# A change to a kernel

A Trainium2 kernel in raw Bass for eight cores. Each change is traced through the code before it is run; then its result is given, and at the end why.

## The inputs

From the reference program:

~~~python
kernel_name = 'mk_seq_preln_d2_jaxref_r8_445b5a'
~~~

The reference program's inputs, by name, type and shape, before any split over the cores:

~~~text
L0_attn_x: float32 [2, 2048, 128]
L0_attn_w_qkv: float32 [128, 384]
L0_attn_w_proj: float32 [128, 128]
L0_attn_b_proj: float32 [128]
L0_ffn_w_gate: float32 [352, 128]
L0_ffn_w_up: float32 [352, 128]
L0_ffn_w_down: float32 [128, 352]
L1_attn_la_wqs: float32 [16, 128, 64]
L1_attn_la_wks: float32 [16, 128, 64]
L1_attn_la_wvs: float32 [16, 128, 64]
L1_attn_la_pw: float32 [1024, 128]
L1_attn_la_pb: float32 [128]
L1_attn_la_g: float32 [128]
L1_attn_la_b: float32 [128]
L1_attn_lf_w1: float32 [128, 512]
L1_attn_lf_b1: float32 [512]
L1_attn_lf_w2: float32 [512, 128]
L1_attn_lf_b2: float32 [128]
L1_attn_lf_g: float32 [128]
L1_attn_lf_b: float32 [128]
L1_attn_sa_wqs: float32 [16, 128, 64]
L1_attn_sa_wks: float32 [16, 128, 64]
L1_attn_sa_wvs: float32 [16, 128, 64]
L1_attn_sa_pw: float32 [1024, 128]
L1_attn_sa_pb: float32 [128]
L1_attn_sa_g: float32 [128]
L1_attn_sa_b: float32 [128]
L1_attn_pf_w1: float32 [128, 512]
L1_attn_pf_b1: float32 [512]
L1_attn_pf_w2: float32 [512, 128]
L1_attn_pf_b2: float32 [128]
L1_attn_pf_g: float32 [128]
L1_attn_pf_b: float32 [128]
L1_ffn_Wqkv: float32 [6, 128, 3072]
L1_ffn_q_scale: float32 [6, 64]
L1_ffn_k_scale: float32 [6, 64]
L1_ffn_Wo: float32 [6, 1024, 128]
L1_ffn_ln_g: float32 [6, 128]
L1_ffn_ln_b: float32 [6, 128]
L1_ffn_W1: float32 [6, 128, 682]
L1_ffn_b1: float32 [6, 682]
L1_ffn_W2: float32 [6, 341, 128]
L1_ffn_b2: float32 [6, 128]
~~~

## The kernel

This version passes the check below. Parts that the changes do not touch are left out, as marked.

~~~python
from contextlib import ExitStack
import concourse.bass as bass
from concourse import mybir
from concourse.alu_op_type import AluOpType as ALU
import numpy as np
F32 = mybir.dt.float32
BF16 = mybir.dt.bfloat16
ACT = mybir.ActivationFunctionType
AX = mybir.AxisListType
P = 128
D = 128
BATCH, SEQ = 2, 2048
NCORES = 8
CPB = NCORES // BATCH
NT = SEQ // P
NTB = NT
CH = 4
NC = NT // CH
CW = CH * P
EPS = 1e-5
W32 = 32
NWIN = SEQ // W32
NTD = 6
# ... lines 24 to 28 left out
H0, HD0 = 16, 8
NPART = 3
PAIRS = ((0, 0), (0, 1), (1, 0), (1, 1), (0, 2), (2, 0))
HALF = 64
MROW = 32
HPG = 4
NG0 = H0 // HPG
QC = 512
H, HD = 16, 64
# ... lines 38 to 56 left out
class Kit:
# ... lines 58 to 61 left out
    def sb(self, name, shape, dt=F32):
        return self.ctx.enter_context(self.nc.sbuf_tensor(self.tag + name, shape, dt))
    def ps(self, name, shape, dt=F32):
        return self.ctx.enter_context(self.nc.psum_tensor(self.tag + name, shape, dt))
    def sem(self, name):
        self.sems.append(self.nc.alloc_semaphore(name=self.tag + name))
        return self.sems[-1]
# ... lines 69 to 77 left out
    for to, src in moves:
# ... lines 79 to 83 left out
        stored, loaded = k.sem("stored"), k.sem("loaded")
# ... lines 85 to 94 left out
        eps = k.sb("eps", [P, 1])
# ... lines 96 to 130 left out
def window_pass(nc, R, w, const, prefetch):
    W = W32
# ... lines 133 to 144 left out
        pS = k.ps("pS", [P, 2, 512])
# ... lines 146 to 163 left out
                nc.tensor.transpose(x_bank, R[:, t, :], const["ident"][:, :]).then_inc(x_T, 1)
# ... lines 165 to 173 left out
            def scores(t, r):
                if r == 0:
                    pe.wait_ge(t_sb, upto(t, 4))
                    pe.wait_ge(shifted, upto(t - 1))
                    pe.wait_ge(x_s, upto(min(t + 2, NT - 1)))
                    pe.wait_ge(y_sb, upto(t - 2))
                for i in range(HP):
                    for q in range(WPT):
                        lo = W * q
                        last = nc.tensor.matmul(pS[lo:lo + W, r, i * W:(i + 1) * W], qT[64 * r:64 * r + 64, i, lo:lo + W],
                                                kT[64 * r:64 * r + 64, i, lo:lo + W], start=True, stop=True,
                                                skip_group_check=True)
                if r == 1:
                    last.then_inc(scored, 1)
# ... lines 188 to 303 left out
def moments(nc, dve, st, mv, src, n=CH):
# ... lines 305 to 308 left out
        last = nc.vector.bn_aggr(mv[:, i, :], st[:, i, :])
    return last
def normalise(nc, dve, out, src, mv, sd, rs, n=CH):
# ... lines 312 to 314 left out
        last = nc.vector.tensor_scalar(out[:, i, :], src[:, i, :], mv[:, i, 0:1], rs[:, i:i + 1],
                                       ALU.subtract, ALU.mult)
    return last
def relu_pass(nc, tag, R, w, const, prefetch=(), n_chunks=NC, ch=CH, plain=None):
    AHEAD = min(3, n_chunks)
    NJ = F1 // P
    with ExitStack() as ctx:
# ... lines 322 to 334 left out
        py = k.ps("py", [P, CW])
# ... lines 336 to 357 left out
        def _(pe):
            def step(c, p):
                one = has(c - 1, n_chunks)
# ... lines 361 to 370 left out
                        last = nc.tensor.transpose(pa[:, i * P:(i + 1) * P], x1[:, c % (AHEAD + 1), i, :], const["ident"][:, :])
# ... lines 372 to 382 left out
        def _(act):
# ... lines 384 to 389 left out
            def step(c, p):
# ... lines 391 to 453 left out
def split_qkv_pass(nc, R, x, Vc, scratch, stacks, w, const, moves, fp4):
    with ExitStack() as ctx:
# ... lines 456 to 460 left out
        rest = k.sb("rest", [P, 2, CW])
        parts = k.sb("parts", [P, 2, 2, NPART, CW], BF16)
# ... lines 463 to 468 left out
        qk_ps, high, middle, split = k.sem("qk_ps"), k.sem("high"), k.sem("middle"), k.sem("split")
# ... lines 470 to 476 left out
        def first_stacks(half, r):
            cols = slice(half * SEQ // 2, (half + 1) * SEQ // 2)
            q = of_parity(scratch["q"][:, 0:HPG * HD0, cols], r)
            k2 = scratch["k"][0:HPG, :, cols].rearrange("(jj r) (a d) t -> r a d jj t", r=2, d=HD0)[r]
            lo, late = HALF * r, HALF * r + MROW + NPART
            places = [("q", q, (0, 0, 1, 1), (0, 2)), ("k", k2, (0, 1, 0, 1), (2, 0))]
            moves = []
            for name, parts_of, low, high in places:
                rows = [lo + HD0 * i for i in range(4)] + [late, late + HD0]
# ... lines 486 to 491 left out
        def _(pe):
# ... lines 493 to 496 left out
                    last = nc.tensor.transpose(pa[:, i * P:(i + 1) * P], xn[:, i, :], const["ident"][:, :])
# ... lines 498 to 501 left out
            for c in range(NC):
                pe.wait_ge(n_T, upto(c))
                pe.wait_ge(split, upto(c - 2))
# ... lines 505 to 516 left out
        def _(act):
            def first(c):
                act.wait_ge(momented, upto(c))
                nc.scalar.activation(sd[:, :], mv[:, :, 1], ACT.Sqrt, bias=const["eps"][:, 0:1]).then_inc(rooted, 1)
                act.wait_ge(n_ps, upto(c))
                act.wait_ge(v_ps, upto(c - 2))
                nc.scalar.copy(xnT[:, c % 2, :], pa[:, :]).then_inc(n_T, 1)
# ... lines 524 to 526 left out
            for c in range(NC):
                act.wait_ge(qk_ps, upto(c))
                act.wait_ge(written[c % 2], upto(c // 2 - 1, NW))
                nc.scalar.copy(parts[:, c % 2, :, 0, :], pqk[:, c % 2, :, :]).then_inc(high, 1)
# ... lines 531 to 538 left out
                if c == NC // 2:
                    for earlier in range(c):
                        parts_landed(act, earlier)
                    for to, src in first_stacks(0, 1):
                        act.dma_start(to, src).then_inc(odd_stacked, 16)
            for c in range(NC // 2, NC):
                parts_landed(act, c)
            for to, src in first_stacks(1, 1):
                act.dma_start(to, src).then_inc(odd_stacked, 16)
            act.wait_ge(fp4_in, 16 * len(fp4.moves))
# ... lines 549 to 551 left out
        def _(dve):
            nc.vector.memset(const["eps"][:, :], EPS).then_inc(eps_set, 1)
            nc.vector.memset(Vc[:, :, :, :, :], 1.0).then_inc(ones, 1)
            def norm(c):
                src = R[:, c * CH:(c + 1) * CH, :]
                dve.wait_ge(x_in[c], 16)
                moments(nc, dve, st, mv, src).then_inc(momented, 1)
                dve.wait_ge(rooted, upto(c))
                dve.wait_ge(n_ps, upto(c - 1))
                normalise(nc, dve, xn, src, mv, sd, rs).then_inc(n_sb, 1)
                dve.drain()
            norm(0)
            for c in range(NC):
# ... lines 565 to 567 left out
                dve.wait_ge(high, upto(c))
# ... lines 569 to 572 left out
                nc.vector.tensor_tensor(out=parts[:, p, :, 2, :], in0=rest[:, :, :], in1=parts[:, p, :, 1, :],
                                        op=ALU.subtract).then_inc(split, 1)
                dve.drain()
        @block.gpsimd
        def _(pool):
# ... lines 578 to 581 left out
            nc.gpsimd.memset(stacks["none"][:, :].bitcast(F32), 0.0)
            for lo in (MROW, HALF + MROW):
                pool.drain()
                nc.gpsimd.memset(stacks["q"][lo:lo + NPART].bitcast(F32), 0.0)
                pool.drain()
                nc.gpsimd.memset(stacks["k"][lo:lo + NPART].bitcast(F32), two_ones)
        @block.sync
        def _(sp):
            def load(c):
                tiles = slice(c * CH, (c + 1) * CH)
                sp.dma_start(R[:, tiles, :], x[c * CW:(c + 1) * CW, :].rearrange("(t p) f -> p t f", p=P)).then_inc(x_in[c], 16)
            load(0)
            sp.dma_start(const["ident"][:, :], const["ident_d"]).then_inc(ident_in, 16)
# ... lines 595 to 601 stand in the diff
            for to, src in fp4.moves:
                sp.dma_start(to, src).then_inc(fp4_in, 16)
            for c in range(NC):
                sp.wait_ge(split, upto(c))
                cols = slice(c * CW, (c + 1) * CW)
                sp.dma_start(scratch["q"][:, :, cols].rearrange("a p t -> p a t"),
                             parts[:, c % 2, 0, :, :]).then_inc(written[c % 2], 16)
                for a in range(NPART):
                    sp.dma_start(scratch["k"][:, a * HD0:(a + 1) * HD0, cols],
                                 parts[:, c % 2, 1, a, :]).then_inc(written[c % 2], 16)
                if c == NC // 2:
                    for earlier in range(c):
                        parts_landed(sp, earlier)
                    for to, src in first_stacks(0, 0):
                        sp.dma_start(to, src).then_inc(even_stacked, 16)
            for c in range(NC // 2, NC):
                parts_landed(sp, c)
            for to, src in first_stacks(1, 0):
                sp.dma_start(to, src).then_inc(even_stacked, 16)
            sp.wait_ge(rest_in, 16 * len(others))
            sp.wait_ge(even_stacked, 16 * 2 * len(first_stacks(0, 0)))
            sp.wait_ge(odd_stacked, 16 * 2 * len(first_stacks(0, 1)))
def full_attention_pass(nc, Vc, AO, scratch, stacks, const, fp4):
    qst, kst, vst = stacks["q"], stacks["k"], stacks["v"]
# ... lines 626 to 639 stand in the diff
        pS = k.ps("pS", [P, 4, 512])
# ... lines 641 to 781 stand in the diff
                bank_free(use)
                for qt in range(NQT):
# ... lines 784 to 873 stand in the diff
                dve.drain()
                o = bank(use).rearrange("p (a d) -> p a d", d=32)
                nc.vector.reciprocal(rs[:, :].unsqueeze(2), o[:, :, HD0:HD0 + 1])
                dve.drain()
                nc.vector.tensor_tensor(out=AO[:, n, :, :], in0=o[:, :, 0:HD0],
                                        in1=bcast(rs[:, :], HD0), op=ALU.mult).then_inc(o_out, 1)
            def round_weights():
                fp4_levels(nc, dve, fp4.ws[:, :, :], fp4.ax[:, :, :], fp4.n, fp4.buf, halved, lambda: None)
                dve.wait_ge(signed, 1)
                nc.vector.tensor_tensor(out=fp4.ws[:, :, :], in0=fp4.buf["lev"][:, :, :], in1=fp4.sg[:, :, :], op=ALU.mult)
# ... lines 884 to 889 stand in the diff
                    output(use)
def head_output_pass(nc, AO, R, w, const):
    NQ, NQT = SEQ // QC, QC // P
    with ExitStack() as ctx:
        k = Kit(nc, ctx, "ho_")
        at = k.sb("at", [P, 2, CH, D])
        aT = k.sb("aT", [P, 2, CW])
        pa, py = k.ps("pa", [P, 2, CW]), k.ps("py", [P, 2, CW])
# ... lines 898 to 905 left out
                    last = nc.tensor.transpose(pa[:, c % 2, i * P:(i + 1) * P], at[:, c % 2, i, :], const["ident"][:, :])
# ... lines 907 to 918 left out
        def _(act):
            def gather(c):
                act.wait_ge(a_ps, upto(c - 2))
                for g in range(NG0):
                    src = AO[:, g * NQ + c, :, :].rearrange("p (t j) d -> p t (j d)", j=HPG)
# ... lines 924 to 926 left out
            for c in range(NC):
# ... lines 928 to 931 left out
                nc.scalar.copy(aT[:, c % 2, :], pa[:, c % 2, :]).then_inc(a_T, 1)
        @block.vector
        def _(dve):
# ... lines 935 to 937 left out
            for c in range(NC):
                r4 = R[:, c * CH:(c + 1) * CH, :]
                dve.wait_ge(y_ps, upto(c))
                nc.vector.tensor_tensor(out=r4, in0=r4, in1=py[:, c % 2, :].rearrange("p (a n) -> p a n", n=D),
                                        op=ALU.add).then_inc(y_in, 1)
# ... lines 943 to 954 left out
        self.moves = [(self.ws[0:m, o + j * nbx:o + (j + 1) * nbx, :].rearrange("p a b -> p (a b)"), src[j * P:j * P + m, :])
                      for o, src in ((0, a["L0_ffn_w_gate"]), (3 * nbx, a["L0_ffn_w_up"]))
                      for j, m in enumerate(F_CHUNKS)]
# ... lines 958 to 961 left out
    nc.vector.tensor_reduce(bm, x, AX.X, ALU.max, apply_absolute_value=True)
# ... lines 963 to 982 left out
def fp4_pass(nc, R, fp4, const, prefetch=()):
    NBX, NBH = D // FB, F0 // FB
    FCH, ws = F_CHUNKS, fp4.ws
    with ExitStack() as ctx:
# ... lines 987 to 1007 left out
        py = k.ps("py", [P, CW])
# ... lines 1009 to 1033 left out
        def _(pe):
            def turn(c, i):
                pe.wait_ge(t_sb, upto(c, CH, i - 2 - CH + 1))
                for j, m in enumerate(FCH):
                    last = nc.tensor.transpose(pt[0:m, i % 2, j * P:(j + 1) * P], hq[:, i, j * P:j * P + m],
                                               const["ident"][:, :])
                last.then_inc(t_ps, 1)
# ... lines 1041 to 1048 left out
            def gates(c, tiles):
                pe.wait_ge(x_T, upto(c))
                for i in tiles:
                    first = c * CH + i < 2
# ... lines 1053 to 1067 left out
            for n, (m, of) in enumerate(weight_parts):
                if n >= 2:
                    pe.wait_ge(w_sb, n - 1)
                rows = of.shape[0]
                nc.tensor.transpose(pt[0:m, n % 2, 0:rows], of, const["ident"][0:rows, 0:rows]).then_inc(w_ps, 1)
# ... lines 1073 to 1087 left out
                        last = nc.tensor.transpose(pa[:, i * P:(i + 1) * P], xq[:, i, :], const["ident"][:, :])
                    last.then_inc(x_ps, 1)
        @block.scalar
        def _(act):
# ... lines 1092 to 1109 left out
            for c in range(NC + 2):
                now, one = has(c, NC), has(c - 1, NC)
# ... lines 1112 to 1146 left out
        def _(pool):
            def step(c, p):
# ... lines 1149 to 1157 left out
        def _(dve):
# ... lines 1159 to 1169 left out
            def step(c, p):
                if c >= 2 and has(c - 1, NC):
                    gated(c - 1, (0, 1))
                if has(c, NC):
                    src = R[:, c * CH:(c + 1) * CH, :]
# ... lines 1175 to 1206 left out
def row(a, n=P):
    return a.unsqueeze(0).broadcast_to([P, n])
def global_attention_stage(nc, X, fp4, a, scratch, const):
    with ExitStack() as ctx:
        k = Kit(nc, ctx, "A_")
        w = {"qkv": k.sb("qkv", [P, 3 * D]), "proj": k.sb("proj", [P, D]), "bias": k.sb("bias", [P, D])}
        AO = k.sb("AO", [P, NT, H0, HD0])
        Vc = k.sb("Vc", [P, NG0, NTB, HPG, HD0 + 1])
        moves = {"qkv": a["L0_attn_w_qkv"],
                 "others": [(w["proj"][:, :], a["L0_attn_w_proj"]), (w["bias"][:, :], row(a["L0_attn_b_proj"]))]}
        stacks = {"q": k.sb("qst", [P, 2, HPG // 2, SEQ], BF16), "k": k.sb("kst", [P, 2, HPG // 2, SEQ], BF16),
                  "v": k.sb("vst", [P, 2, NTB, HPG, 32]), "none": k.sb("none", [NPART, SEQ], BF16)}
# ... lines 1219 to 1247 left out
def across_pass(nc, E, Q, w, const, prefetch):
    NS, G = NT // 2, 4
    W = NWIN
# ... lines 1251 to 1263 left out
        pS = k.ps("pS", [P, 2, 512])
# ... lines 1265 to 1284 left out
                    last = nc.tensor.transpose(pt[:, X_BANK, i * P:(i + 1) * P], src, const["ident"][:, :])
# ... lines 1286 to 1300 left out
            def scores(s, r):
                if r == 0:
                    pe.wait_ge(t_sb, upto(s, NF))
                    pe.wait_ge(shifted, upto(s - 1))
                for i in range(HP):
                    for g in range(G):
                        last = nc.tensor.matmul(
                            pS[W32 * g:W32 * g + W32, r, i * W:(i + 1) * W], qT[64 * r:64 * r + 64, i, W32 * g:W32 * g + W32],
                            kT[64 * r:64 * r + 64, g // 2, i, W * (g % 2):W * (g % 2) + W], start=True, stop=True,
                            skip_group_check=True)
                if r == 1:
                    last.then_inc(scored, 1)
# ... lines 1313 to 1445 left out
        window_pass(nc, E, weights.w, const, prefetch=weights.feed("la", "lf") + prefetch)
# ... lines 1447 to 1449 left out
        across_pass(nc, E, Q, weights.w, const, prefetch=weights.feed("sa", "pf"))
# ... lines 1451 to 1473 left out
        moves = [(self.w1[:, :], a["L1_ffn_W1"][l]),
                 (self.w2[:, 0:2, :], w2[0:2 * P, :].rearrange("(c p) n -> p c n", p=P)),
                 (self.w2[0:JW2[2], 2, :], w2[2 * P:F2, :]),
                 (self.w2[ONE_ROW:ONE_ROW + 1, 2, :], a["L1_ffn_b2"][l:l + 1]),
                 (self.g[:, :], a["L1_ffn_ln_g"][l].unsqueeze(1)), (self.b[:, :], a["L1_ffn_ln_b"][l].unsqueeze(1))]
# ... lines 1479 to 1490 left out
def rotary_stage(nc, R, sets, tab, const):
# ... lines 1492 to 1497 left out
    W, SCALE = 2 * W32, 8.0
    with ExitStack() as ctx:
# ... lines 1500 to 1525 left out
        pS = k.ps("pS", [P, 2, 512])
# ... lines 1527 to 1534 left out
        s_ps, momented, ln_inverted, n_sb = k.sem("s_ps"), k.sem("momented"), k.sem("ln_inverted"), k.sem("n_sb")
# ... lines 1536 to 1540 left out
        turn = [("normed", 4), ("c0", 1), ("c1", 1), ("c2", 1), ("out", 3), ("c3", 1), ("down", 4), ("shift", 3), ("x", -1)]
        place = {use: i for i, (use, _) in enumerate(turn)}
# ... lines 1543 to 1545 left out
        def bank(use, t):
            return pt[:, slot(use, t) % 2, :]
# ... lines 1548 to 1589 left out
        def _(pe):
# ... lines 1591 to 1613 left out
            def scores(t, r):
                if r == 0:
                    pe.wait_ge(t_sb, upto(t, 4))
                    pe.wait_ge(k_next, upto(t - 1))
                    pe.wait_ge(shifted, upto(t - 1))
                    if has(t - 3, n_items):
                        pe.wait_ge(h_sb, upto(t - 3, NJ2))
                    for half in range(2):
                        rows = slice(64 * half, 64 * half + 64)
                        nc.tensor.matmul(pS[:, half, :], tab["spread"][rows, :],
                                         tab["mask"][rows, tile[t]:tile[t] + 1, :].broadcast_to([64, HP, W]),
                                         start=True, stop=False, skip_group_check=True)
                for i in range(HP):
                    for q in range(WPT):
                        lo = W32 * q
                        last = nc.tensor.matmul(
                            pS[lo:lo + W32, r, i * W:(i + 1) * W], qT[64 * r:64 * r + 64, i, lo:lo + W32],
                            kT[64 * r:64 * r + 64, t % 2, i, lo:lo + W], start=False, stop=True, skip_group_check=True)
                if r == 1:
                    last.then_inc(scored, 1)
# ... lines 1634 to 1667 left out
                nc.tensor.matmul(o[:, 0:64], const["ident"][:, :], mid[:, t % 4, 0:64], start=True, stop=True)
# ... lines 1669 to 1695 left out
            for t in range(n_items + 4):
                now, one, two, three, four = (has(t - i, n_items) for i in range(5))
# ... lines 1698 to 1736 left out
        def _(act):
# ... lines 1738 to 1742 left out
            def features(t, c):
# ... lines 1744 to 1746 left out
                src = bank(f"c{c}", t).rearrange("p (a n) -> p a n", n=P)
# ... lines 1748 to 1773 left out
            def exps(t):
                act.wait_ge(shifted, upto(t))
                act.wait_ge(scaled, upto(t - 1))
                nc.scalar.activation(pr[:, :], z[:, :], ACT.Exp, scale=SCALE).then_inc(exped, 1)
            def output(t):
# ... lines 1779 to 1782 left out
            def next_keys(t):
                act.wait_ge(t_sb, upto(t, 4))
                nc.scalar.activation(kT[:, (t + 1) % 2, :, 0:W32], kT[:, t % 2, :, P:P + W32], ACT.Copy,
                                     scale=tab["kfac"][:, 0:1]).then_inc(k_next, 1)
# ... lines 1787 to 1802 left out
            for t in range(n_items + 4):
                now, one, two, three, four = (has(t - i, n_items) for i in range(5))
# ... lines 1805 to 1841 left out
        def _(dve):
# ... lines 1843 to 1854 left out
            def rotate(t, c):
# ... lines 1856 to 1861 left out
                src = pj[:, c % 2, :].rearrange("p (h d) -> p h d", d=HD)
# ... lines 1863 to 1911 left out
            def fed(t):
                dve.wait_ge(f_ps, upto(t))
                nc.vector.tensor_tensor(out=R[:, tile[t], :], in0=mid[:, t % 4, :],
                                        in1=bank("down", t)[:, 0:D], op=ALU.add).then_inc(f_sb, 1)
            def row_moments(t):
                dve.wait_ge(s_ps, upto(t))
# ... lines 1918 to 1920 left out
            for t in range(-1, n_items + 4):
                now, one, two, three, four = (has(t - i, n_items) for i in range(5))
# ... lines 1923 to 1953 left out
        def _(pool):
# ... lines 1955 to 1991 left out
            for t in range(n_items + 2):
# ... lines 1993 to 2008 left out
                pool.wait_ge(added, upto(t, 4))
                pool.wait_ge(t_ps, upto(t - 1, 4))
                for c in range(4):
                    nc.gpsimd.tensor_tensor(
                        out=qn[:, c, :].rearrange("p (h d) -> p h d", d=HD),
                        in0=qc[:, c, :].rearrange("p (h d) -> p h d", d=HD),
# ... lines 2015 to 2028 stand in the diff
        tables = rotary_tables(rk)
        rotary = [RotaryWeights(nc, Kit(nc, ctx, f"D_{i}_"), a) for i in range(2)]
        Y = k.sb("Y", [P, NT, D])
        with ExitStack() as stage:
            window = WindowWeights(Kit(nc, stage, "C_"), a)
            fp4_pass(nc, X, fp4, const,
                     prefetch=window.attention("la", W32))
            add_norm_pass(nc, "n1_", X, Y, NT, False)
            window_stage(nc, Y, window, order, const,
                         table_moves(tables, a) + rotary[0].projections(0) + rotary[0].output(0) + rotary[0].feed(0))
        add_norm_pass(nc, "n2_", X, Y, NTD, True)
        rotary_stage(nc, Y, rotary, tables, const)
        add_pass(nc, X, Y)
# ... lines 2042 to 2044 left out
def host_tables(s):
# ... lines 2046 to 2048 left out
    half = np.arange(0, HD, 2, dtype=f32)
    inv_freq = (f32(1.0) / f32(10000.0) ** (half / f32(HD))).astype(f32)
    place = (first_window(s) * W32 + np.arange(NTD * P)) % SEQ
    freqs = place.astype(f32)[:, None] * inv_freq[None, :]
    base = (half.astype(np.float64) + 0.4 * HD) / (1.4 * HD)
    scale = base[None, :] ** ((p[:, None] - P // 2) / 16.0)
# ... lines 2055 to 2063 left out
    mask[:] = np.where((i < j) | (i > j + W32), -1e30, 0.0)[:, None, :]
    inner = np.ones((P, NTD))
    for t in np.flatnonzero(place[::P] == 0):
        mask[:W32, t, :W32] = -1e30
        mask[64:64 + W32, t, :W32] = -1e30
        inner[:, t] = 0.0
    shift = np.zeros((P, 3, P))
    shift[p[:-1], 0, p[1:]] = 1.0
    shift[P - 1, 1, 0] = 1.0
    shift[P - 1, 2, 0] = inner[0, 1]
    first = np.arange(P) < W32
    spread = np.where(((p % 64) < W32)[:, None], first[None, :], ~first[None, :]) * (p[:, None] % W32 == np.arange(P)[None, :] % W32)
    own = (p[:, None] % W32 == np.arange(NWIN)[None, :])
# ... lines 2077 to 2083 stand in the diff
        "c_kfac": np.tile(base ** (P / 16.0), 4).astype(f32)[:, None],
        "c_inner": inner.astype(f32),
        "c_shift": shift.astype(f32),
        "c_own64": own.astype(f32),
        "c_own32": own32.astype(f32),
    }
def kernel(**inputs):
# ... lines 2091 to 2093 left out
    weights = {n: np.ascontiguousarray(v) for n, v in inputs.items() if n != "L0_attn_x"}
    x = np.ascontiguousarray(inputs["L0_attn_x"])
# ... lines 2096 to 2106 left out
    for core in range(NCORES):
# ... lines 2108 to 2110 left out
        rows = min((NTD - 1) * P, SEQ - start)
        y[b, start + skip:start + rows] = result.results[core]["out"][skip:rows]
    return y
~~~

## The check

Each version is built for the chip and then run in the instruction-level simulator with its race detector on. The run must end, and the outputs must be finite and agree with the reference within bounds. A version can fail by a data race, a semaphore race, a deadlock, NaN or inf, wrong values, a read of memory that it has not written, or a refusal by the build. The simulator fills memory that was never written with NaN and refuses most reads of bytes that still belong to an earlier tile.

## Change 1, to the kernel above

~~~diff
--- before.py
+++ after.py
@@ -595,7 +595,7 @@
             sp.dma_start(w["qkv"][:, :], moves["qkv"]).then_inc(qkv_in, 16)
             for c in range(1, NC):
                 load(c)
-            others = [(const["identb"][:, :], const["identb_d"])] + moves["others"]
+            others = moves["others"]
             for to, src in others:
                 sp.dma_start(to, src).then_inc(rest_in, 16)
             sp.wait_ge(fp4_zeroed, 1)
@@ -626,14 +626,23 @@
     KT, NQ, NQT, NKB = NTB, SEQ // QC, QC // P, SEQ // 512
     NGRP = NG0
     STEPS = NGRP * NQ
-    NU = HPG * NQT * NKB
+    NROW = STEPS * NQT
+    PER_ROW = HPG * NKB - 2
+    FOLDED = 128
     K = len(PAIRS) * HD0 + NPART
+    ORDER = ("S00 S01 M1 S10 S11 M0 V0 M0 E1 M1 E0 V1 M1",
+             "S00 M0 S01 M1 S10 S11 V0 M1 V1",
+             "S00 S01 M0 M1 S10 S11 V0 M0 V1",
+             "S00 S01 M0 M1 S10 S11 V0 M0 V1")
     with ExitStack() as ctx:
         k = Kit(nc, ctx, "fa_")
         pe_ = k.sb("pexp", [P, 2, HPG, QC])
+        pair_out, excess = k.sb("pair", [P, 2, 512]), k.sb("excess", [P, 2, 256])
+        pair_max = k.sb("pair_max", [P, 2, 2, FOLDED])
         mxb = k.sb("mxb", [P, NQT, HPG, NKB])
         mx, mr = k.sb("mx", [P, NQT, HPG]), k.sb("mr", [P, NQT, HPG])
-        mpart = k.sb("mpart", [P, NQT, HPG, NPART], BF16)
+        mpart = k.sb("mpart", [P, NQT, 32], BF16)
+        mT = k.sb("mT", [P, NQT, 32], BF16)
         oS = k.sb("oS", [P, QC])
         rs = k.sb("rs", [P, NQT * HPG])
         pM = k.ps("pM", [P, 3, 512])
@@ -641,141 +650,196 @@
         pO = k.ps("pO", [P, 512])
         stacked = [[k.sem(f"stacked{p}_{j}") for j in range(HPG)] for p in range(2)]
         v_in, max_ps, max_sb, max_done = k.sem("v_in"), k.sem("max_ps"), k.sem("max_sb"), k.sem("max_done")
-        m_split, m_ps, m_row = k.sem("m_split"), k.sem("m_ps"), k.sem("m_row")
-        s_ps, e_sb, pv_done = k.sem("s_ps"), k.sem("e_sb"), k.sem("pv_done")
+        padded, m_split, turned, m_out = k.sem("padded"), k.sem("m_split"), k.sem("turned"), k.sem("m_out")
+        m_row = [k.sem(f"m_row{qt}") for qt in range(NQT)]
+        pair_ps, pair_done, folded, pv_done = k.sem("pair_ps"), k.sem("pair_done"), k.sem("folded"), k.sem("pv_done")
         halved, signed = k.sem("halved"), k.sem("signed")
         o_sb, o_tp, o_out = k.sem("o_sb"), k.sem("o_tp"), k.sem("o_out")
         block = ctx.enter_context(nc.Block())
-        units = [(n, qt, 2 * jj + r, kb) for n in range(STEPS) for qt in range(NQT) for jj in range(HPG // 2)
-                 for kb in range(NKB) for r in (1, 0)]
-        LAST_OF_QT = (HPG - 2, NKB - 1)
-        LEAD, OUT_KT, ROW_LAG = 12, 1, 2
-        PER_HALF = 2
-        stream, opening, beside, closing = [], {}, {}, {}
-        def put(slot, use):
-            slot.append(len(stream))
-            stream.append(use)
-        first, rows_due = [], {}
-        for i, u in enumerate(units[0:NU + LEAD]):
-            put(first, ("unit",) + u)
-            qt, of_qt = divmod(i, NU // NQT)
-            if of_qt == LEAD // 2 and qt:
-                put(first, ("row", 0, qt - 1))
-        done = NU + LEAD
+        LEAD, PAIR_LEAD, PAIR_AT, TURN_LAG, OUT_KT = 20, 6, 4, 4, 1
+        order = [o.split() for o in ORDER]
+        halves = [int(tok[1]) for o in order for tok in o if tok[0] == "M"]
+        assert len(halves) == PER_ROW and halves.count(0) == PER_ROW // 2
+        def of_row(s):
+            left = {r: [(2 * jj + r, kb) for jj in range(HPG // 2) for kb in range(NKB) if (jj, kb) != (0, 0)]
+                    for r in range(2)}
+            return [(s,) + left[halves[(i - LEAD) % PER_ROW]].pop(0) for i in range(PER_ROW)]
+        units = [u for s in range(NROW) for u in of_row(s)]
+        ordinal = {u: i for i, u in enumerate(units)}
+        program = []
+        done = 0
+        def put_unit():
+            nonlocal done
+            if done < len(units):
+                program.append(("unit",) + units[done])
+                done += 1
+        def put_pair(s):
+            if s < NROW:
+                program.append(("pair", s))
+        put_pair(0)
+        while done < NQT * PER_ROW + LEAD:
+            if done % PER_ROW == PAIR_AT and done // PER_ROW + 1 < PAIR_LEAD:
+                put_pair(done // PER_ROW + 1)
+            put_unit()
         for n in range(STEPS):
             for kt in range(KT):
-                for use in rows_due.pop((n, kt), []):
-                    put(opening.setdefault((n, kt), []), use)
-                for hp in range(2):
-                    slot = beside.setdefault((n, kt, hp), [])
-                    for u in units[done:done + PER_HALF]:
-                        put(slot, ("unit",) + u)
-                        if u[2:] == LAST_OF_QT:
-                            rows_due.setdefault((n, kt + ROW_LAG), []).append(("row", u[0], u[1]))
-                    done += PER_HALF
+                for tok in order[kt % 4]:
+                    if tok[0] == "S":
+                        program.append(("score", n, kt, int(tok[1]), int(tok[2])))
+                    elif tok[0] == "V" and (n or kt):
+                        program.append(("times_v",) + ((n, kt - 1) if kt else (n - 1, KT - 1)) + (int(tok[1]),))
+                    elif tok == "E1":
+                        put_pair(n * NQT + kt // 4 + PAIR_LEAD)
+                    elif tok[0] == "M":
+                        put_unit()
                 if kt == OUT_KT and n:
-                    put(closing.setdefault((n, kt), []), ("output", n - 1))
-        last = []
-        put(last, ("output", STEPS - 1))
-        assert done >= len(units) and not rows_due
+                    program.append(("output", n - 1))
+        program += [("times_v", STEPS - 1, KT - 1, hp) for hp in range(2)] + [("output", STEPS - 1)]
+        assert done == len(units)
+        stream = [use for use in program if use[0] in ("unit", "output")]
         index = {use: i for i, use in enumerate(stream)}
-        ordinal = {u: i for i, u in enumerate(units)}
-        def pair(hp):
-            return slice(2 * hp, 2 * hp + 2)
+        pairs = [use for use in program if use[0] == "pair" or (use[0] == "score" and use[4] == 1)]
+        place = {("exp",) + use[1:4] if use[0] == "score" else use: i for i, use in enumerate(pairs)}
         def bank(use):
             return pM[:, index[use] % 3, :]
+        def pair_banks(i):
+            return slice(2 * (i % 2), 2 * (i % 2) + 2)
         def stack(j):
             lo = HALF * (j % 2)
             return slice(lo, lo + K)
         def max_rows(j):
             lo = HALF * (j % 2) + MROW
             return slice(lo, lo + NPART)
-        def load(eng, gi, heads):
-            par = gi % 2
-            for j in heads:
+        def stack_moves(gi):
+            par, moves = gi % 2, []
+            for j in range(HPG):
                 h, lo, jj = gi * HPG + j, HALF * (j % 2), j // 2
                 late = lo + MROW + NPART
                 q = scratch["q"][:, h * HD0:(h + 1) * HD0, :]
                 k2 = scratch["k"][h].rearrange("(a d) t -> a d t", d=HD0)
                 k = scratch["k"][h:h + 1]
-                moves = [(qst[lo:lo + 16, par, jj, :], q[0:1].broadcast_to([2, HD0, SEQ])),
-                         (qst[lo + 16:lo + 32, par, jj, :], q[1:2].broadcast_to([2, HD0, SEQ])),
-                         (qst[late:late + HD0, par, jj, :], q[0]),
-                         (qst[late + HD0:late + 2 * HD0, par, jj, :], q[2]),
-                         (kst[lo:lo + 32, par, jj, :], k[:, 0:2 * HD0, :].broadcast_to([2, 2 * HD0, SEQ])),
-                         (kst[late:late + HD0, par, jj, :], k2[2]),
-                         (kst[late + HD0:late + 2 * HD0, par, jj, :], k2[0])]
+                of_head = [(qst[lo:lo + 16, par, jj, :], q[0:1].broadcast_to([2, HD0, SEQ])),
+                           (qst[lo + 16:lo + 32, par, jj, :], q[1:2].broadcast_to([2, HD0, SEQ])),
+                           (qst[late:late + HD0, par, jj, :], q[0]),
+                           (qst[late + HD0:late + 2 * HD0, par, jj, :], q[2]),
+                           (kst[lo:lo + 32, par, jj, :], k[:, 0:2 * HD0, :].broadcast_to([2, 2 * HD0, SEQ])),
+                           (kst[late:late + HD0, par, jj, :], k2[2]),
+                           (kst[late + HD0:late + 2 * HD0, par, jj, :], k2[0])]
                 if gi >= 2:
-                    moves.append((qst[max_rows(j), par, jj, :], stacks["none"][0:NPART, :]))
-                assert len(moves) == N_MOVES + (gi >= 2)
-                for to, src in moves:
-                    eng.dma_start(to, src).then_inc(stacked[par][j], 16)
+                    of_head.append((qst[max_rows(j), par, jj, :], stacks["none"][0:NPART, :]))
+                assert len(of_head) == N_MOVES + (gi >= 2)
+                moves += [(j, to, src) for to, src in of_head]
+            return moves
         N_MOVES = 7
         def loaded(gi):
             return 16 * {1: N_MOVES, 2: N_MOVES + 1, 3: 2 * N_MOVES + 1}[gi]
         @block.sync
         def _(sp):
-            load(sp, 1, range(HPG))
-            for gi in range(2, NGRP):
-                sp.wait_ge(o_out, (gi - 1) * NQ)
-                load(sp, gi, range(HPG))
+            def load(gi, moves):
+                for j, to, src in moves:
+                    sp.dma_start(to, src).then_inc(stacked[gi % 2][j], 16)
+            def rows(s):
+                n, qt = divmod(s, NQT)
+                sp.wait_ge(turned, s + 1)
+                sp.dma_start(scratch["rows"][s], mT[:, qt, :]).then_inc(m_out, 16)
+                sp.wait_ge(m_out, 16 * (s + 1))
+                parts = scratch["rows"][s].rearrange("(g c) q -> c g q", g=4)
+                q0 = n % NQ * QC + qt * P
+                for r in range(2):
+                    for jj in range(HPG // 2):
+                        c = (2 * jj + r) * NPART
+                        sp.dma_start(qst[max_rows(r), n // NQ % 2, jj, q0:q0 + P].rearrange("c (g q) -> c g q", g=4),
+                                     parts[c:c + NPART]).then_inc(m_row[qt], 16)
+            load(1, stack_moves(1))
+            FIRST_ROW, OVER = NQT + 2, 8
+            for s in range(NROW):
+                rows(s)
+                gi, piece = divmod(s - FIRST_ROW, NQ * NQT)
+                gi += 2
+                if 2 <= gi < NGRP and piece < OVER:
+                    if piece == 0:
+                        sp.wait_ge(o_out, (gi - 1) * NQ)
+                    moves = stack_moves(gi)
+                    size = len(moves) // OVER
+                    load(gi, moves[piece * size:(piece + 1) * size])
         @block.gpsimd
         def _(pool):
             def take(gi):
                 nc.gpsimd.tensor_copy(vst[:, gi % 2, :, :, 0:HD0 + 1], Vc[:, gi, :, :, :]).then_inc(v_in, 1)
-            def split(n, qt):
-                pool.wait_ge(max_done, n * NQT + qt + 1)
-                pool.wait_ge(m_ps, max(n * NQT + qt + 1 - NQT, 0))
+            def split(s):
+                qt = s % NQT
+                pool.wait_ge(max_done, s + 1)
+                pool.wait_ge(turned, max(s + 1 - NQT, 0))
                 high, rest = mx[:, qt, :], mr[:, qt, :]
+                parts = mpart[:, qt, 0:HPG * NPART].rearrange("p (j i) -> p j i", i=NPART)
                 for i in range(NPART):
-                    last = nc.gpsimd.tensor_copy(mpart[:, qt, :, i], high)
+                    last = nc.gpsimd.tensor_copy(parts[:, :, i], high)
                     if i + 1 < NPART:
                         pool.drain()
-                        nc.gpsimd.tensor_tensor(out=rest, in0=high, in1=mpart[:, qt, :, i], op=ALU.subtract)
+                        nc.gpsimd.tensor_tensor(out=rest, in0=high, in1=parts[:, :, i], op=ALU.subtract)
                         pool.drain()
                         high = rest
                 last.then_inc(m_split, 1)
+            def fold(s):
+                pool.wait_ge(pair_done, place["pair", s] + 1)
+                for half, to in ((256, pair_out[:, :, 0:256]), (FOLDED, pair_max[:, s % 2, :, :])):
+                    one, other, over = pair_out[:, :, 0:half], pair_out[:, :, half:2 * half], excess[:, :, 0:half]
+                    nc.gpsimd.tensor_tensor(out=over, in0=other, in1=one, op=ALU.subtract)
+                    pool.drain()
+                    nc.gpsimd.tensor_scalar(over, over, 3e38, 0.0, ALU.min, ALU.max)
+                    pool.drain()
+                    last = nc.gpsimd.tensor_tensor(out=to, in0=one, in1=over, op=ALU.add)
+                    if half > FOLDED:
+                        pool.drain()
+                last.then_inc(folded, 1)
+            nc.gpsimd.memset(mpart[:, :, :], 0.0)
+            pool.drain()
             take(0)
             take(1)
-            for n in range(STEPS):
+            fold(0)
+            for s in range(NROW):
+                split(s)
+                if s + 1 < NROW:
+                    fold(s + 1)
+                n, qt = divmod(s, NQT)
                 gi = n // NQ
-                if n % NQ == 2 and 2 <= gi + 1 < NGRP:
-                    pool.wait_ge(o_out, gi * NQ)
+                if n % NQ == 2 and qt == 0 and 2 <= gi + 1 < NGRP:
+                    pool.wait_ge(o_out, (gi - 1) * NQ + NQ)
                     take(gi + 1)
-                for qt in range(NQT):
-                    split(n, qt)
             pool.wait_ge(halved, 1)
             nc.gpsimd.tensor_tensor(out=fp4.sg[:, :, :], in0=fp4.sg[:, :, :], in1=bcast(fp4.buf["hs"][:, :], FB),
                                     op=ALU.mult).then_inc(signed, 1)
         @block.tensor
         def _(pe):
+            seen = set()
             def bank_free(use):
                 if index[use] < 3:
                     return
                 what, *of = stream[index[use] - 3]
                 if what == "unit":
                     pe.wait_ge(max_sb, ordinal[tuple(of)] + 1)
-                elif what == "row":
-                    pe.wait_ge(m_row, of[0] * NQT + of[1] + 1)
                 else:
                     pe.wait_ge(o_out, of[0] + 1)
+            def product(to, s, j, kb):
+                n, qt = divmod(s, NQT)
+                gi, q0 = n // NQ, n % NQ * QC + qt * P
+                if gi and (gi, j) not in seen:
+                    seen.add((gi, j))
+                    pe.wait_ge(stacked[gi % 2][j], loaded(gi))
+                rows = stack(j)
+                return nc.tensor.matmul(to, qst[rows, gi % 2, j // 2, q0:q0 + P],
+                                        kst[rows, gi % 2, j // 2, kb * 512:(kb + 1) * 512], start=True, stop=True)
             def max_unit(use):
-                _, n, qt, j, kb = use
-                gi, q0 = n // NQ, n % NQ * QC + qt * P
-                if gi and (n % NQ, qt, kb) == (0, 0, 0):
-                    pe.wait_ge(stacked[gi % 2][j], loaded(gi))
                 bank_free(use)
-                rows = stack(j)
-                nc.tensor.matmul(bank(use), qst[rows, gi % 2, j // 2, q0:q0 + P],
-                                 kst[rows, gi % 2, j // 2, kb * 512:(kb + 1) * 512], start=True, stop=True).then_inc(max_ps, 1)
-            def max_row(use):
-                _, n, qt = use
-                pe.wait_ge(m_split, n * NQT + qt + 1)
-                bank_free(use)
-                for j in range(HPG):
-                    last = nc.tensor.matmul(bank(use)[max_rows(j), j // 2 * P:(j // 2 + 1) * P], mpart[:, qt, j, :],
-                                            const["identb"][:, :], start=True, stop=True)
-                last.then_inc(m_ps, 1)
+                product(bank(use), *use[1:]).then_inc(max_ps, 1)
+            def pair_free(i):
+                pe.wait_ge(pair_done, max(i - 1, 0))
+            def max_pair(use):
+                i = place[use]
+                pair_free(i)
+                for j in (1, 0):
+                    last = product(pS[:, 2 * (i % 2) + j, :], use[1], j, 0)
+                last.then_inc(pair_ps, 1)
             def turn_output(use):
                 n = use[1]
                 pe.wait_ge(o_sb, n + 1)
@@ -784,90 +848,80 @@
                     last = nc.tensor.transpose(bank(use)[:, qt * P:(qt + 1) * P], oS[:, qt * P:(qt + 1) * P],
                                                const["ident"][:, :])
                 last.then_inc(o_tp, 1)
-            def through_bank(i):
-                {"unit": max_unit, "row": max_row, "output": turn_output}[stream[i][0]](stream[i])
-            def scores(n, kt, hp):
+            def score(use):
+                _, n, kt, hp, r = use
                 par, q0 = n // NQ % 2, n % NQ * QC
-                slot = beside[n, kt, hp]
-                if kt == 0 and hp == 0:
-                    pe.wait_ge(m_row, (n + 1) * NQT)
-                pe.wait_ge(e_sb, max((n * KT + kt) * 2 + (hp - 1), 0))
-                for r in range(2):
-                    rows = stack(r)
-                    last = nc.tensor.matmul(pS[:, 2 * hp + r, :], kst[rows, par, hp, kt * P:(kt + 1) * P],
-                                            qst[rows, par, hp, q0:q0 + QC], start=True, stop=True)
-                    if r == 1:
-                        last.then_inc(s_ps, 1)
-                    for i in slot[r:r + 1]:
-                        through_bank(i)
-            def times_v(n, kt, hp):
+                i = place["exp", n, kt, hp]
+                if (kt, hp, r) == (0, 0, 0):
+                    for qt in range(NQT):
+                        pe.wait_ge(m_row[qt], 16 * HPG * (n + 1))
+                if r == 0:
+                    pair_free(i)
+                rows = stack(r)
+                last = nc.tensor.matmul(pS[:, 2 * (i % 2) + r, :], kst[rows, par, hp, kt * P:(kt + 1) * P],
+                                        qst[rows, par, hp, q0:q0 + QC], start=True, stop=True)
+                if r == 1:
+                    last.then_inc(pair_ps, 1)
+            def times_v(use):
+                _, n, kt, hp = use
                 if kt == 0 and hp == 0:
                     pe.wait_ge(v_in, n // NQ + 1)
                     pe.wait_ge(o_sb, n)
-                pe.wait_ge(e_sb, (n * KT + kt) * 2 + (hp + 1))
+                pe.wait_ge(pair_done, place["exp", n, kt, hp] + 1)
                 for j in (2 * hp, 2 * hp + 1):
                     last = nc.tensor.matmul(pO[32 * j:32 * j + 32, :], vst[:, n // NQ % 2, kt, j, :], pe_[:, kt % 2, j, :],
                                             start=(kt == 0), stop=(kt == KT - 1))
                 if hp == 1:
                     last.then_inc(pv_done, 1)
-            for i in first:
-                through_bank(i)
-            for n in range(STEPS):
-                for kt in range(KT):
-                    for i in opening.get((n, kt), []):
-                        through_bank(i)
-                    scores(n, kt, 0)
-                    scores(n, kt, 1)
-                    for hp in range(2):
-                        if kt:
-                            times_v(n, kt - 1, hp)
-                        elif n:
-                            times_v(n - 1, KT - 1, hp)
-                    for i in closing.get((n, kt), []):
-                        through_bank(i)
-            for hp in range(2):
-                times_v(STEPS - 1, KT - 1, hp)
-            for i in last:
-                through_bank(i)
+            step = {"unit": max_unit, "pair": max_pair, "output": turn_output, "score": score, "times_v": times_v}
+            for use in program:
+                step[use[0]](use)
         @block.scalar
         def _(act):
-            def rows(slot):
-                for i in slot:
-                    if stream[i][0] == "row":
-                        _, n, qt = stream[i]
-                        q0 = n % NQ * QC + qt * P
-                        act.wait_ge(m_ps, n * NQT + qt + 1)
-                        for r in range(2):
-                            last = nc.scalar.copy(qst[max_rows(r), n // NQ % 2, :, q0:q0 + P],
-                                                  bank(stream[i])[max_rows(r), 0:HPG // 2 * P].rearrange("p (j q) -> p j q", q=P))
-                        last.then_inc(m_row, 1)
             def output(n):
                 act.wait_ge(pv_done, (n + 1) * KT)
                 act.wait_ge(o_tp, n)
                 nc.scalar.copy(oS[:, :], pO[:, :]).then_inc(o_sb, 1)
+            def copy_pair(i, s):
+                act.wait_ge(pair_ps, i + 1)
+                act.wait_ge(folded, s)
+                nc.scalar.copy(pair_out[:, :, :], pS[:, pair_banks(i), :]).then_inc(pair_done, 1)
+            def exps(i, n, kt, hp):
+                act.wait_ge(pair_ps, i + 1)
+                act.wait_ge(pv_done, max(n * KT + (kt - 1), 0))
+                nc.scalar.activation(pe_[:, kt % 2, 2 * hp:2 * hp + 2, :], pS[:, pair_banks(i), :],
+                                     ACT.Exp, scale=float(HD0) ** -0.5).then_inc(pair_done, 1)
             nc.scalar.preload_act_table_set(EXP_SET)
-            rows(first)
-            for n in range(STEPS):
-                for kt in range(KT):
-                    rows(opening.get((n, kt), []))
-                    for hp in range(2):
-                        act.wait_ge(s_ps, (n * KT + kt) * 2 + (hp + 1))
-                        act.wait_ge(pv_done, max(n * KT + (kt - 1), 0))
-                        nc.scalar.activation(pe_[:, kt % 2, 2 * hp:2 * hp + 2, :], pS[:, pair(hp), :],
-                                             ACT.Exp, scale=float(HD0) ** -0.5).then_inc(e_sb, 1)
-                    if n and kt == 0:
+            for i, use in enumerate(pairs):
+                if use[0] == "pair":
+                    copy_pair(i, use[1])
+                else:
+                    _, n, kt, hp, _ = use
+                    exps(i, n, kt, hp)
+                    if n and (kt, hp) == (0, 1):
                         output(n - 1)
             output(STEPS - 1)
         @block.vector
         def _(dve):
             def maximum(use):
-                _, n, qt, j, kb = use
-                dve.wait_ge(max_ps, ordinal[n, qt, j, kb] + 1)
+                _, s, j, kb = use
+                n, qt = divmod(s, NQT)
+                i = ordinal[s, j, kb]
+                dve.wait_ge(max_ps, i + 1)
                 nc.vector.tensor_reduce(mxb[:, qt, j, kb:kb + 1], bank(use), AX.X, ALU.max).then_inc(max_sb, 1)
-                if (j, kb) == LAST_OF_QT:
+                if i % PER_ROW == PER_ROW - 1:
                     dve.drain()
-                    dve.wait_ge(m_split, max(n * NQT + qt + 1 - NQT, 0))
+                    dve.wait_ge(folded, s + 1)
+                    nc.vector.tensor_reduce(mxb[:, qt, 0:2, 0], pair_max[:, s % 2, :, :], AX.X, ALU.max)
+                    dve.drain()
+                    dve.wait_ge(m_split, max(s + 1 - NQT, 0))
                     nc.vector.tensor_reduce(mx[:, qt, :], mxb[:, qt, :, :], AX.X, ALU.max).then_inc(max_done, 1)
+                if i % PER_ROW == TURN_LAG - 1 and s:
+                    turn(s - 1)
+            def turn(s):
+                dve.wait_ge(m_split, s + 1)
+                dve.wait_ge(m_out, 16 * max(s + 1 - NQT, 0))
+                nc.vector.transpose(mT[:, s % NQT, :], mpart[:, s % NQT, :]).then_inc(turned, 1)
             def output(use):
                 n = use[1]
                 dve.wait_ge(o_tp, n + 1)
@@ -884,6 +938,8 @@
             for use in stream:
                 if use[0] == "unit":
                     maximum(use)
+                    if use == ("unit",) + units[-1]:
+                        turn(NROW - 1)
                 elif use[0] == "output":
                     if use[1] == STEPS - 1:
                         round_weights()
@@ -2015,14 +2071,15 @@
                         in1=bcast(rc[:, 8 * c:8 * c + 8], HD), op=ALU.mult).then_inc(normed, 1)
 def preln_program(nc, a, out):
     parts = {"q": nc.dram_tensor("q_parts", (NPART, P, SEQ), BF16).ap(),
-             "k": nc.dram_tensor("k_parts", (H0, NPART * HD0, SEQ), BF16).ap()}
+             "k": nc.dram_tensor("k_parts", (H0, NPART * HD0, SEQ), BF16).ap(),
+             "rows": nc.dram_tensor("max_rows", (H0 // HPG * NT, P, W32), BF16).ap()}
     order = nc.dram_tensor("reorder", (SEQ, D), F32).ap()
     with ExitStack() as ctx:
         k = Kit(nc, ctx, "")
         stored = k.sem("stored")
         X = k.sb("X", [P, NT, D])
-        const = {"ident": k.sb("ident", [P, P]), "identb": k.sb("identb", [P, P], BF16), "eps": k.sb("eps", [P, 1]),
-                 "ident_d": a["c_ident"], "identb_d": a["c_identb"]}
+        const = {"ident": k.sb("ident", [P, P]), "eps": k.sb("eps", [P, 1]),
+                 "ident_d": a["c_ident"]}
         fp4 = Fp4Weights(k, a)
         global_attention_stage(nc, X, fp4, a, parts, const)
         rk = Kit(nc, ctx, "T_")
@@ -2077,7 +2134,6 @@
     own32 = (p[:, None] % 32 == np.arange(32)[None, :])
     return {
         "c_ident": np.eye(P, dtype=f32),
-        "c_identb": np.eye(P).astype(bf16),
         "c_rot": rot.astype(f32),
         "c_mask": mask.astype(bf16),
         "c_spread": spread.astype(bf16),
~~~

### Trace

1. The hunks in order:
- `split_qkv_pass`: `others` loses the identb load, and `rest_in` counts one DMA fewer.
- Setup of `full_attention_pass`: `NROW`, `PER_ROW`, `ORDER`; new SBUF `pair_out`, `excess`, `pair_max`, `mT`; `mpart` becomes [P, NQT, 32].
- Semaphores: `padded`, `turned`, `m_out`, `m_row[4]`, `pair_ps`, `pair_done`, `folded` replace `m_ps`, `s_ps`, `e_sb`.
- Schedule: one `program` list with `stream` (pM banks) and `pairs` (pS banks).
- SP: `rows(s)` carries the maxima through DRAM `scratch["rows"]` into `qst`; stack loads are cut into 8 pieces from `FIRST_ROW`.
- Pool: padding memset, `split(s)`, `fold(s)`.
- PE: `product`, `max_pair`, `score`, `times_v`. ACT: `copy_pair`, `exps`. DVE: `maximum`, `turn`.
- `preln_program` and `host_tables`: DRAM `rows` added, identb removed.

2. identb. Its only printed reader was `max_row`, which is deleted. `sp.wait_ge(rest_in, 16 * len(others))` uses the new length. This closes.

3. Schedule counts. SEQ = 2048 and QC = 512, so NQ = 4, NQT = 4, NKB = 4, NGRP = 4, STEPS = 16, NROW = 64, PER_ROW = 14. The M tokens number 5+3+3+3 = 14; their halves are 1,0,0,1,1,0,1,1,0,1,0,0,1,0, with seven zeros, so the assert holds. Each `left[r]` has 8-1 = 7 entries. The prelude issues 4*14+20 = 76 units, and 76 % 14 = 6, where `(6 - 20) % 14` = 0 matches the first M token. The total of 64*14 = 896 is reached and capped by `put_unit`, so `done == len(units)` holds. Pairs 0..5 go out in the prelude (done = 0, 4, 18, 32, 46, 60) and pair 6 at the first E1. E0 does nothing.

4. pS banks. Pair i uses banks 0-1 or 2-3 by i % 2. `pe.wait_ge(pair_done, max(i - 1, 0))` requires pairs 0..i-2 evacuated. Pair 0 and 1 wait for 0, pair 2 for 1. The key `("exp",) + use[1:4]` is (n, kt, hp), as `score` looks it up. ACT walks the same `pairs`, so `pair_done` counts in one queue's order. Closed.

5. Could ACT, Pool and DVE block one another? `copy_pair` for row s waits `folded >= s`. Pool runs fold(0), split(0), fold(1), split(1) and so on, so fold(s-1) needs `max_done >= s-1`, meaning row s-2 reduced. Pair s goes out at done = 14(s-1)+4, after all units of row s-2 (last index 14(s-1)-1). For s = 5: done 60, row 3 ends at 55. The final reduction of row 5 is unit 83, and pair 5 precedes it. `turn(s-1)` at the fourth unit of row s waits `m_split >= s`, which needs `max_done` of row s-1, already issued. No cycle here.

6. Does the fold compute the maximum? one + clamp(other - one, 0, 3e38) gives max(one, other) up to rounding, with drains between dependent Pool instructions. `pair_max[:, s % 2]` holds heads 0 and 1, because `max_pair` writes bank 2*(i%2)+j for head j. DVE waits `folded >= s+1` before reading. fold(s+2) follows split(s+1), which waits `max_done >= s+2`, so the slot is free. The operands are SBUF only, and Pool does not touch PSUM. Closed.

7. The transpose. A VectorE transpose works on 32x32 blocks, as the Trainium skill's VectorE page says. For `mpart` [128, 32] it leaves, in partition 32g + c, column c of block g. `rearrange("(g c) q -> c g q", g=4)` collects row c over g, and `c = (2 * jj + r) * NPART` picks head 2jj + r. Columns 12..31 are zeroed by the Pool memset before the first split, whose `m_split` the DVE awaits. The layout is right.

8. SP ordering of one row. `sp.wait_ge(m_out, 16 * (s + 1))` stands between the DRAM store and the read back, and each row stores once, so the completion is exact. Four DMAs then raise `m_row[qt]` by 64. PE waits `16 * HPG * (n + 1)` = 64, 128 and so on. Can increments of another row meet that wait? Rows 0 and 4 share `m_row[0]`, and turn(4) falls at unit 73, inside the 76-unit prelude. No printed SP wait asks for row 0's count on `m_row[0]` before row 4's four DMAs. The Trainium skill's DMA page says two DMAs on one queue are not ordered in completion and warns against a shared semaphore. This remains a possible semaphore race.

9. The rest of the SP loop. `FIRST_ROW, OVER = NQT + 2, 8` gives FIRST_ROW = 6. After rows(s) comes `divmod(s - FIRST_ROW, NQ * NQT)`, then `gi += 2`:
- s = 0..5: quotient -1, gi = 1, skipped.
- s = 6: (0, 0), gi = 2, piece 0, so `sp.wait_ge(o_out, (gi - 1) * NQ)` is a wait for `o_out >= 4`.
- s = 7 and later come behind that wait on the same SP program.
Can o_out reach 4 without rows 7 and up?

10. `o_out` is raised once per step, by the DVE `output`. Value 4 needs outputs of steps 0, 1, 2 and 3. The first score of step 1 runs `pe.wait_ge(m_row[qt], 16 * HPG * (n + 1))` for qt = 0..3, which is 128 each. For qt = 3 this needs rows 3 and 7. rows(7) is not yet issued, so `m_row[3]` stays at 64.

11. Has any output come out by then? `("output", 0)` stands in the program at n = 1, kt = 1, after that score. PE is stopped at S00 of (1, 0), so `turn_output` of step 0 is never issued, `o_tp` stays 0 and `o_out` stays 0. SP waits for 4 for ever. No other engine issues rows(7), because `scratch["rows"]` moves only from SP. PE waits on SP's row 7, and SP waits on PE's steps 0 to 3. The cycle does not depend on timing.

12. Is step 0 reached? Rows 0..3 are issued before s = 6, so `m_row[0..3]` reach 64 and step 0 proceeds. DVE's turn(6) and turn(7) need `m_out` only for rows 2 and 3 and go ahead. The hang comes at the boundary of steps 0 and 1.

13. Remaining places. `seen` makes `product` wait on `stacked` at the first use of each later group and head, units and pairs alike. `times_v` waits `pair_done` past its exp, and exps wait `pv_done >= n*KT + kt - 1`, which frees `pe_[kt % 2]`. SBUF grows by about 8 KiB per partition for pair_out, excess and pair_max; the total cannot be formed because many allocations are left out.

14. Weighing. The possible semaphore race of step 8 depends on whether row 0's DMAs can still be in flight when row 4's are issued, and dozens of matmuls and reductions lie between. The cycle of steps 9 to 11 is certain on every schedule: SP stops behind row 6 for `o_out >= 4`, while step 1 needs row 7. The forecast is a deadlock.

Verdict before the run: it deadlocks (chance of passing: 3 in 100).

### Result

The version failed with a semaphore race.

~~~text
SemaphoreRace: SP (I-487) increments semaphore 117:fa_m_row0 from 64 to 80 and is not ordered after PE (I-2626)'s wait for it >= 64, which can be met by SP (I-459) (incremented it to 16), SP (I-460) (incremented it to 32), SP (I-461) (incremented it to 48), SP (I-462) (incremented it to 64) and also by SP (I-460) (incremented it to 32), SP (I-461) (incremented it to 48), SP (I-462) (incremented it to 64) and this update: on hardware the wait may pass after either.
~~~

## Trying a fix

Step 8 found it: I-459 to I-462 are row 0's DMAs, I-487 row 4's first on `m_row[0]`, and PE's wait for 64 is step 0's. `rows(s)` must await the previous round's full count. Steps 9 to 11 hold too, so stack loading must start later.

~~~diff
--- before.py
+++ after.py
@@ -744,4 +744,5 @@
                 sp.dma_start(scratch["rows"][s], mT[:, qt, :]).then_inc(m_out, 16)
                 sp.wait_ge(m_out, 16 * (s + 1))
+                sp.wait_ge(m_row[qt], 16 * HPG * n)
                 parts = scratch["rows"][s].rearrange("(g c) q -> c g q", g=4)
                 q0 = n % NQ * QC + qt * P
@@ -752,5 +753,5 @@
                                      parts[c:c + NPART]).then_inc(m_row[qt], 16)
             load(1, stack_moves(1))
-            FIRST_ROW, OVER = NQT + 2, 8
+            FIRST_ROW, OVER = (NQ + 1) * NQT + 2, 8
             for s in range(NROW):
                 rows(s)
~~~

Every increment of `m_row[qt]` in a later round now follows the full count of the round before, so no wait can borrow it. `FIRST_ROW` becomes 22: rows 16 to 19 are out before SP waits for `o_out >= 4`, and row 35 before the wait for 8. The eight pieces end at rows 29 and 45, ahead of pairs 32 and 48. The remaining risk is a further fault in the new fold or transpose, behind the first race. Chance of passing: 83 in 100.

The patched version passed the check.

The run confirms that the two hunks together pass; neither was tested alone, and the patched version was not run on a chip. The wait on `m_row[qt]` cures the race: a row's DMAs cannot be issued before the previous round's count is full. For `qt` 1 to 3 the order already held. The later `FIRST_ROW` removes the cycle that no run had reached.

## Why change 1 failed

The message reports an increment that is not ordered after a wait which it can help to meet. Such an increment is safe when it is ordered after that wait, or after the increments that the wait counted; here it was ordered after neither. The DMA page of the Trainium skill gives the reason: DMAs in flight on one semaphore can fill a wait before the earlier one has landed.

Before the change no DMA raised `m_row`. ACT copied each row into `qst` and raised it by one, in its own order, and PE asked for the running total.

The cycle has a rule of its own: SP may stop for `o_out` only when every row that this count rests on has been issued. Output 3 follows step 4's first score, so rows 0 to 19 must come first.

The trace in hindsight. Step 8 had the race, with `turn(4)` at unit 73 inside the 76-unit prelude. Step 14 then called it only possible, because "dozens of matmuls and reductions lie between". Elapsed work is no ordering; the message objects to a missing order, whatever the timing. The trace also never asked which fault comes first. Row 4 is issued before SP's `o_out` wait at s = 6, and step 0's PE wait precedes step 1's, where the hang would show.

The general count was missed too. Row 4(n+1) is turned at unit 56n + 73, below 56n + 76, the first unit after step n's first score, while the next row is turned at 56n + 87. Among the four semaphores the race is that of qt = 0, which fits `fa_m_row0`.

Step 5 has a slip that leaves its conclusion standing. Its `done = 14(s-1)+4` for pair s holds only in the prelude, for s = 1 to 5; from pair 6 on, E1 puts it at 14(s-1)+9, still after row s-2.

The deadlock of steps 9 to 11 follows from the code, though no run shows it. The patched version lacks it: its `FIRST_ROW` is 22, which puts the `o_out >= 4` wait behind rows 0 to 19.

To carry over. When DMAs of successive rounds share a completion semaphore and a wait asks for the earlier round's count alone, check that before the next round's first DMA can be issued either the waiter has passed its wait or the earlier round's count is complete, by a chain of waits and not by the work in between. With two faults in hand, place both on the timeline before ranking them.
